# A change to a kernel

A Trainium2 kernel in raw Bass. Each change is traced through the code before it is run; then its result is given, and at the end why.

## The inputs

From the reference program:

~~~python
kernel_name = 'mk_conv_seq_d2_conv_nhwc384_r4_8acd6d'
~~~

The reference program's inputs, by name, type and shape:

~~~text
x: float32 [16, 16, 16, 96]
L0_conv_n1_g: float32 [96]
L0_conv_n1_b: float32 [96]
L0_conv_w_in: float32 [96, 192]
L0_conv_b_in: float32 [192]
L0_conv_k_conv: float32 [3, 3, 1, 192]
L0_conv_on_g: float32 [192]
L0_conv_on_b: float32 [192]
L0_conv_w_out: float32 [192, 96]
L0_conv_b_out: float32 [96]
L0_conv_n2_g: float32 [96]
L0_conv_n2_b: float32 [96]
L0_conv_w1: float32 [96, 384]
L0_conv_b1: float32 [384]
L0_conv_w2: float32 [384, 96]
L0_conv_b2: float32 [96]
L1_conv_norm1_scale: float32 [96]
L1_conv_norm1_bias: float32 [96]
L1_conv_Wu: float32 [96, 96]
L1_conv_bu: float32 [96]
L1_conv_Wg: float32 [96, 96]
L1_conv_bg: float32 [96]
L1_conv_A: float32 [96, 96]
L1_conv_norm2_scale: float32 [96]
L1_conv_norm2_bias: float32 [96]
L1_conv_mlp_w1: float32 [96, 384]
L1_conv_mlp_b1: float32 [384]
L1_conv_mlp_w2: float32 [384, 96]
L1_conv_mlp_b2: float32 [96]
~~~

## The kernel

This version passes the check below. Parts that the changes do not touch are left out, as marked.

~~~python
from contextlib import ExitStack
import concourse.bass as bass
from concourse import mybir
F32 = mybir.dt.float32
F32R = mybir.dt.float32r
ALU = mybir.AluOpType
ACT = mybir.ActivationFunctionType
IMAGES, SIDE, D = 16, 16, 96
INNER, HIDDEN, STEPS = 2 * D, 4 * D, 8
DECAY, GAIN = 0.6, 0.4
P = 128
TOKENS = SIDE * SIDE
TILES = IMAGES // 2
TILE = 2 * TOKENS
CHUNKS = TILE // P
HB = INNER - P
HJ = HIDDEN // P
ROW = SIDE + 2
IMG = (SIDE + 1) * ROW
BANK = 512
AT_A = BANK - IMG
AT_B = ROW + 2
TAPS = [(dy, dx) for dy in (-1, 0, 1) for dx in (-1, 0, 1)]
EPS0, EPS1 = 1e-5, 1e-6
QS = 2 * STEPS - 1
SEEDS = 2 * (STEPS - 1)
T_BANK = 0
V_BANK = 6
M1_BANK = (V_BANK, 7, 1)
REC_BANK = (4, 2, 5, 3)
PREP_LHS = 6
PREP_WIN = 11
PREP_WOUT = 15
PREP_BIAS0 = 18
PREP_BROW = 19
PREP_WOC = 22
PREP_W1 = 25
PREP_WUT = 28
PREP_BU = 29
PREP_BG = 30
PREP_ALL = PREP_BG + HJ
COLS = (["n1_g", "n1_b", "b_inA", "b_inB"] + [f"kA{t}" for t in range(9)] + [f"kB{t}" for t in range(9)]
# ... lines 43 to 47 left out
def tile_known(t):
    return not isinstance(t, int) or 0 <= t < TILES
def peeled(i, k):
    return isinstance(i, int) and i == k
def is_last(t):
    return peeled(t, TILES - 1)
def wait(engine, sem, count):
    if not isinstance(count, int) or count > 0:
        engine.wait_ge(sem, count)
def build(nc, x, cols_d, rows_d, w0_d, w1_d, mix_d, ident_d, out):
    x_d = x.rearrange("(t i p) f -> t p i f", i=2, p=P)
    out_d = out.rearrange("(t i p) f -> t p i f", i=2, p=P)
    with ExitStack() as ctx:
        def sb(name, cols, dt=F32, rows=P):
            return ctx.enter_context(nc.sbuf_tensor(name, [rows, cols], dt))
        def sem(name):
            return ctx.enter_context(nc.semaphore(name))
        pA = ctx.enter_context(nc.psum_tensor("pA", [P, 2 * BANK], F32))
        bank = {b: ctx.enter_context(nc.psum_tensor(f"bank{b}", [P, 512], F32)) for b in (0, 1, 4, 5, 6, 7)}
        bank[2], bank[3] = pA[:, 0:BANK], pA[:, BANK:2 * BANK]
# ... lines 68 to 84 left out
        a_i, a_half, wuT, wuai = sb("a_i", D), sb("a_half", D), sb("wuT", D), sb("wuai", D)
        bias = sb("bias", 16)
        brow = sb("brow", D)
        B = {n: bias[:, k:k + 1] for k, n in enumerate(
# ... lines 89 to 95 left out
        st2, var2, rs2, ng2 = sb("st2", 12), sb("var2", 4), sb("rs2", 4), sb("ng2", 4)
        stm, varm, rsm = sb("stm", 12), sb("varm", 4), sb("rsm", 4)
        st3, var3, rs3 = sb("st3", 12), sb("var3", 4), sb("rs3", 4)
        st4, var4, rs4 = sb("st4", 12), sb("var4", 4), sb("rs4", 4)
        power, minus = (sb(n, 4) for n in ("power", "minus"))
        xn1, xn2, xn3, xn4 = (sb(f"xn{k}", CHUNKS * D) for k in (1, 2, 3, 4))
        xc1, xc2, xc3, xc4 = (sb(f"xc{k}", TILE) for k in (1, 2, 3, 4))
        xh1, xh2, xh3, xh4 = (sb(f"xh{k}", TILE, F32R) for k in (1, 2, 3, 4))
        xl1, xl2, xl3, xl4 = (sb(f"xl{k}", TILE, F32R) for k in (1, 2, 3, 4))
        cA = [sb(f"cA{k}", (2 * SIDE + 1) * SIDE) for k in range(2)]
        cB = [sb(f"cB{k}", TOKENS) for k in range(2)]
        local = sb("local", 2 * 2 * INNER)
        mixed = sb("mixed", 2 * 2 * INNER)
        mcA, mcB = sb("mcA", TILE), sb("mcB", TOKENS)
        xb, x2 = sb("xb", CHUNKS * D), sb("x2", CHUNKS * D)
        hid = sb("hid", HJ * TILE)
        th, nu, vh, q, h8 = (sb(n, TILE) for n in ("th", "nu", "vh", "q", "h8"))
        x4, x4b, y = sb("x4", CHUNKS * D), sb("x4b", CHUNKS * D), sb("y", CHUNKS * D)
        hid1 = sb("hid1", HJ * TILE)
        s = {n: sem(n) for n in (
            "cols_loaded", "ident_loaded", "rows_loaded", "w0_loaded", "w0_rest_loaded", "mix_loaded",
            "w1_loaded", "ones_set", "pads_zero", "prep", "prep_psum", "prep_high", "prep_low",
            "x_loaded", "bn1_step", "var1_ready", "ln1_step", "xn1_ready", "trx_done", "x1_split", "x1_lo",
# ... lines 119 to 121 left out
            "hid_psum", "gelu_done", "w2_done", "x3_ready",
            "bn3_step", "var3_ready", "ln3_step", "xn3_ready", "tr3_done", "x3_split", "x3_lo", "ugv_psum",
            "ugv_ready", "bits_set", "seeded", "step_done", "q_ready", "h8_ready", "trh_done", "x4_ready",
            "bn4_step", "var4_ready", "ln4_step", "xn4_ready", "x4b_ready", "tr4_done", "x4_split", "x4_lo",
            "hid1_psum", "gelu1_done", "m2_done", "y_ready", "y_stored")}
        block = ctx.enter_context(nc.Block())
        def x_tile(t):
            return x_all[:, bass.ts(t, CHUNKS * D)]
        def half(h):
            return slice(h * TOKENS, (h + 1) * TOKENS)
        def rec(k, h):
            return bank[REC_BANK[2 * h + k % 2]][0:D, 0:TOKENS]
        def run(engine, body0, body1, turn, head=lambda i: None):
            for i in range(-2, 3):
                body0(i)
            for i in range(3, TILES - 2):
                body0(i)
            for i in range(TILES - 2, TILES + 1):
                body0(i)
                head(i)
            turn()
            body1(1)
            body1(2)
            for i in range(3, TILES - 2):
                body1(i)
            for i in range(TILES - 2, TILES + 2):
                body1(i)
        def ln2_bank(t):
            return bank[1 if t >= TILES - 2 else 0]
        def w_out_bank(t):
            return bank[1 if t >= TILES - 1 else 0]
        def vgu_bank(t):
            return (2, 3, T_BANK) if peeled(t, 0) else M1_BANK
# ... lines 155 to 161 left out
        def image(p, at):
            return p[:, at:at + SIDE * ROW].rearrange("c (r w) -> c r w", w=ROW)[:, :, 0:SIDE]
        @block.sync
        def _(sp):
            sp.dma_start(x_tile(0).rearrange("p (i f) -> p i f", i=2), x_d[0]).then_inc(s["x_loaded"], 16)
            sp.dma_start(w0[:, 0:W0_EARLY], w0_d[:, 0:W0_EARLY]).then_inc(s["w0_loaded"], 16)
            sp.dma_start(w0[:, W0_EARLY:], w0_d[:, W0_EARLY:]).then_inc(s["w0_rest_loaded"], 16)
            def load_x(t):
                sp.wait_ge(s["x_loaded"], 16 * t)
                sp.dma_start(x_tile(t).rearrange("p (i f) -> p i f", i=2), x_d[t]).then_inc(s["x_loaded"], 16)
            load_x(1)
            sp.dma_start(mix[:, :].rearrange("p (k n) -> p k n", k=2),
                         mix_d.rearrange("(k p) n -> p k n", p=P)).then_inc(s["mix_loaded"], 16)
            load_x(2)
            sp.dma_start(w1[:, :], w1_d).then_inc(s["w1_loaded"], 16)
            for t in range(3, TILES):
                load_x(t)
            for t in range(TILES):
                sp.wait_ge(s["y_ready"], t + 1)
                sp.dma_start(out_d[t], y[:, :].rearrange("p (i f) -> p i f", i=2)).then_inc(s["y_stored"], 16)
            sp.wait_ge(s["y_stored"], 16 * TILES)
        @block.gpsimd
        def _(pool):
# ... lines 185 to 189 left out
            pool.wait_ge(s["ones_set"], 3)
            def split_low(lo, v, hi):
                return pool.tensor_tensor(lo[0:D, :], v[0:D, :], hi[0:D, :].bitcast(F32), ALU.subtract)
            def inverse_std(rs, var, step):
                pool.tensor_tensor(rs[:, :], var[:, :], power[:, :], ALU.pow).then_inc(step, 1)
            def minus_mean(ng, st, step):
                pool.tensor_tensor(ng[:, :], st[:, 1:12:3], minus[:, :], ALU.mult).then_inc(step, 1)
            def normalize(xn, v, ng, rs, ready):
                for k in range(CHUNKS):
                    pool.tensor_scalar(xn[:, k * D:(k + 1) * D], v[:, k * D:(k + 1) * D], ng[:, k:k + 1],
                                       rs[:, k:k + 1], ALU.add, ALU.mult).then_inc(ready, 1)
            def add_row(res, v, row, ready):
                pool.tensor_tensor(res.rearrange("p (k c) -> p k c", c=D),
                                   v.rearrange("p (k c) -> p k c", c=D),
                                   row.unsqueeze(1).broadcast_to([P, CHUNKS, D]), ALU.add).then_inc(ready, 1)
            def setup2():
                for count, low, v, high in ((8, w3_l, w3_f, w3_h), (9, m1_l, m1_f, m1_h)):
# ... lines 207 to 209 left out
            def body0(i):
                n, f, c, m, g = i + 2, i + 1, i, i - 1, i - 2
                if tile_known(f):
                    pool.wait_ge(s["x1_split"], 2 * f + 2)
                    wait(pool, s["p_psum"], 2 * f)
                    split_low(xl1, xc1, xh1).then_inc(s["x1_lo"], 1)
                if tile_known(g):
                    add_row(x_tile(g), x2[:, :], rows[:, D:2 * D], s["x2b_ready"])
                if tile_known(n):
                    pool.wait_ge(s["var1_ready"], n + 1)
                    wait(pool, s["xn1_ready"], 4 * n)
                    inverse_std(rs1, var1, s["ln1_step"])
                if tile_known(g):
                    pool.wait_ge(s["x2_split"], 2 * g + 2)
                    wait(pool, s["hid_psum"], 3 * g)
                    split_low(xl2, xc2, xh2).then_inc(s["x2_lo"], 1)
                if tile_known(m):
                    pool.wait_ge(s["varm_ready"], m + 1)
                    inverse_std(rsm, varm, s["lnm_step"])
                    if peeled(i, 1):
                        setup2()
                    pool.wait_ge(s["var2_ready"], m + 1)
                    minus_mean(ng2, st2, s["ln2_step"])
                    inverse_std(rs2, var2, s["ln2_step"])
                    wait(pool, s["tr2_done"], m)
                    pool.wait_ge(s["ln2_step"], 2 * m + 2)
                if tile_known(c):
                    pool.wait_ge(s["x_loaded"], 16 * c + 16)
                    if peeled(i, 0):
                        pool.wait_ge(s["prep"], PREP_BROW)
                    wait(pool, s["x2_ready"], 4 * c)
                    add_row(xb[:, :], x_tile(c), brow[:, :], s["xb_ready"])
                if tile_known(m):
                    normalize(xn2, x2, ng2, rs2, s["xn2_ready"])
            def ln3_std(n):
                if tile_known(n):
                    pool.wait_ge(s["var3_ready"], n + 1)
                    wait(pool, s["xn3_ready"], 4 * n)
                    inverse_std(rs3, var3, s["ln3_step"])
            def ln3_low(f):
                if tile_known(f):
                    pool.wait_ge(s["x3_split"], 2 * f + 2)
                    wait(pool, s["ugv_psum"], 3 * f)
                    split_low(xl3, xc3, xh3).then_inc(s["x3_lo"], 1)
            def head(i):
                if i == TILES - 2:
                    ln3_std(0)
                if i == TILES - 1:
                    ln3_low(0)
                    ln3_std(1)
            def turn():
                body0(TILES + 1)
                ln3_low(1)
                ln3_std(2)
            def body1(i):
                n, f, m = i + 2, i + 1, i - 1
                if tile_known(m):
                    pool.wait_ge(s["var4_ready"], m + 1)
                    wait(pool, s["xn4_ready"], 4 * m)
                    inverse_std(rs4, var4, s["ln4_step"])
                ln3_std(n)
                ln3_low(f)
                if tile_known(m):
                    wait(pool, s["y_ready"], m)
                    add_row(x4b[:, :], x4[:, :], rows[:, 2 * D:3 * D], s["x4b_ready"])
                if tile_known(m) and not is_last(m):
                    pool.wait_ge(s["x4_split"], 2 * m + 2)
                    wait(pool, s["hid1_psum"], 3 * m)
                    split_low(xl4, xc4, xh4).then_inc(s["x4_lo"], 1)
            run(pool, body0, body1, turn, head)
        @block.scalar
        def _(act):
            act.dma_start(cols[:, :], cols_d).then_inc(s["cols_loaded"], 16)
            act.dma_start(ident[:, :], ident_d).then_inc(s["ident_loaded"], 16)
            act.dma_start(rows[:, :], rows_d.broadcast_to([P, 3 * D])).then_inc(s["rows_loaded"], 16)
            def split_high(xc, xh, src, done):
                act.activation(xc, src, ACT.Copy).then_inc(done, 1)
                act.activation(xh, src, ACT.Copy).then_inc(done, 1)
            def setup2():
                act.wait_ge(s["prep"], PREP_BG)
# ... lines 290 to 305 left out
                act.wait_ge(s["prep_high"], 7)
                act.activation(w3_h[0:D, :], w3_f[0:D, :], ACT.Copy).then_inc(s["prep_high"], 1)
                act.activation(m1_h[0:D, :], m1_f[0:D, :], ACT.Copy).then_inc(s["prep_high"], 1)
            def gelu0(g, banks):
                wait(act, s["w2_done"], g)
                for j in range(HJ):
                    act.wait_ge(s["hid_psum"], 3 * g + j + 1)
                    act.activation(hid[:, j * TILE:(j + 1) * TILE], bank[banks[j]][:, :], ACT.Gelu,
                                   bias=B[f"b1_{j}"]).then_inc(s["gelu_done"], 1)
            def split3(f):
                if tile_known(f):
                    act.wait_ge(s["tr3_done"], f + 1)
                    wait(act, s["x3_lo"], f)
                    wait(act, s["ugv_psum"], 3 * f)
                    split_high(xc3[0:D, :], xh3[0:D, :], bank[T_BANK][0:D, :], s["x3_split"])
            def normalize1(n):
                if not tile_known(n):
                    return
                act.wait_ge(s["ln1_step"], n + 1)
                act.wait_ge(s["x_loaded"], 16 * n + 16)
                wait(act, s["trx_done"], n)
                xt = x_tile(n)
                for k in range(CHUNKS):
                    act.activation(xn1[:, k * D:(k + 1) * D], xt[:, k * D:(k + 1) * D], ACT.Copy,
                                   scale=rs1[:, k:k + 1]).then_inc(s["xn1_ready"], 1)
            def first_taps(f):
# ... lines 332 to 338 left out
            def body0(i):
                n, f, m, g = i + 2, i + 1, i - 1, i - 2
                if tile_known(m):
                    for k in range(2):
                        if k == 0:
                            act.wait_ge(s["cT_done"], 2 * m + 2)
                            wait(act, s["mix_done"], 2 * m)
                        act.activation(local[:, k * 384:(k + 1) * 384], bank[4 + k][:, 0:384],
                                       ACT.Copy).then_inc(s["local_ready"], 1)
                if peeled(i, TILES):
                    split3(0)
                if tile_known(f):
                    act.wait_ge(s["trx_done"], f + 1)
                    wait(act, s["x1_lo"], f)
                    wait(act, s["p_psum"], 2 * f)
                    split_high(xc1[0:D, :].rearrange("c (i p a) -> c i a p", i=2, a=2),
                               xh1[0:D, :].rearrange("c (i p a) -> c i a p", i=2, a=2),
                               bank[0][0:D, :].rearrange("c (i a p) -> c i a p", i=2, a=2), s["x1_split"])
                if tile_known(m):
                    wait(act, s["mtr_done"], m)
                    wait(act, s["varm_ready"], m)
                    for a in range(2):
                        act.wait_ge(s["mix_done"], 2 * m + a + 1)
                        act.activation(mixed[:, a * 384:(a + 1) * 384], bank[4 + a][:, 0:384],
                                       ACT.Copy).then_inc(s["mixed_ready"], 1)
                if tile_known(g):
                    act.wait_ge(s["tr2_done"], g + 1)
                    wait(act, s["x2_lo"], g)
                    wait(act, s["hid_psum"], 3 * g)
                    split_high(xc2[0:D, :], xh2[0:D, :], ln2_bank(g)[0:D, :], s["x2_split"])
                if tile_known(m):
                    act.wait_ge(s["mtr_done"], m + 1)
                    wait(act, s["wout_done"], m)
                    act.activation(mcA[:, :], bank[4][:, :], ACT.Copy).then_inc(s["mc_ready"], 1)
                    act.activation(mcB[:, :], bank[5][:, 0:TOKENS], ACT.Copy).then_inc(s["mc_ready"], 1)
                first_w_in = peeled(i, -1)
                if first_w_in:
                    first_taps(f)
                else:
                    normalize1(n)
                if peeled(i, 1):
                    setup2()
                if peeled(i, TILES):
                    evac_ugv(0)
                    for k in range(2):
                        act.wait_ge(s["bits_set"], 2 * k + 2)
                        seed(0, k)
                if tile_known(g) and not is_last(g):
                    gelu0(g, (6, 7, 6))
                if not first_w_in:
                    first_taps(f)
                else:
                    normalize1(n)
            def evac_ugv(c):
                v_bank, g_bank, u_bank = vgu_bank(c)
                act.wait_ge(s["ugv_psum"], 3 * c + 1)
                wait(act, s["seeded"], SEEDS * c)
                act.activation(vh[0:D, :], bank[v_bank][0:D, :], ACT.Identity,
                               bias=B["v_half"][0:D]).then_inc(s["ugv_ready"], 1)
                act.wait_ge(s["ugv_psum"], 3 * c + 2)
                wait(act, s["q_ready"], QS * c)
                act.activation(th[0:D, :], bank[g_bank][0:D, :], ACT.Tanh, bias=B["g_half"][0:D],
                               scale=0.5).then_inc(s["ugv_ready"], 1)
                act.wait_ge(s["ugv_psum"], 3 * c + 3)
                wait(act, s["h8_ready"], c)
                act.activation(nu[0:D, :], bank[u_bank][0:D, :], ACT.Identity, bias=B["u_neg_half"][0:D],
                               scale=-0.5).then_inc(s["ugv_ready"], 1)
                act.wait_ge(s["ugv_ready"], 3 * c + 1)
            def seed(c, k):
                if tile_known(c):
                    for h in range(2):
                        if k != 1:
                            wait(act, s["q_ready"], QS * c + (2 * k - 2 + h if k else h - 1))
                        act.activation(rec(k, h), vh[0:D, half(h)], ACT.Copy).then_inc(s["seeded"], 1)
            def turn():
                seed(0, 2)
                seed(0, 3)
                body0(TILES + 1)
                seed(0, 4)
                split3(1)
                seed(0, 5)
                seed(0, 6)
                gelu0(TILES - 1, M1_BANK)
                act.preload_act_table(ACT.Gelu_apprx_tanh)
            def body1(i):
                f, c, m, g = i + 1, i, i - 1, i - 2
                def gelu(j):
                    if tile_known(g):
                        if j == 0:
                            wait(act, s["m2_done"], g)
                        act.wait_ge(s["hid1_psum"], 3 * g + j + 1)
                        act.activation(hid1[:, j * TILE:(j + 1) * TILE], bank[M1_BANK[j]][:, :],
                                       ACT.Gelu_apprx_tanh, bias=B[f"m1_{j}"]).then_inc(s["gelu1_done"], 1)
                if tile_known(c):
                    evac_ugv(c)
                seed(c, 0)
                seed(c, 1)
                gelu(0)
                gelu(1)
                seed(c, 2)
                gelu(2)
                seed(c, 3)
                split3(f)
                seed(c, 4)
                seed(c, 5)
                seed(c, 6)
                if tile_known(m):
                    act.wait_ge(s["tr4_done"], m + 1)
                    wait(act, s["x4_lo"], m)
                    wait(act, s["hid1_psum"], 3 * m)
                    split_high(xc4[0:D, :], xh4[0:D, :], bank[T_BANK][0:D, :], s["x4_split"])
            act.preload_act_table(ACT.Gelu)
            run(act, body0, body1, turn)
        @block.vector
        def _(dve):
            def pairs(v):
                return [v[:, 2 * a * D:2 * (a + 1) * D].rearrange("p (j c) -> p c j", j=2) for a in range(2)]
            def stats(st, var, sources, width, eps, step, ready, t, between):
                for a, v in enumerate(sources):
                    dve.bn_stats(st[:, 6 * a:6 * a + 6], v).then_inc(step, 1)
                between(0)
                dve.wait_ge(step, 2 * t + 2)
                between(1)
                dve.tensor_scalar(var[:, :], st[:, 2:12:3], 1.0 / width, eps, ALU.mult, ALU.add).then_inc(ready, 1)
            count = [0]
            def prep(instruction):
# ... lines 465 to 473 left out
            def w0s(name, n=P):
                return w0[0:n, W0[name][0]:W0[name][1]]
            def w1s(name, n=P):
                return w1[0:n, W1[name][0]:W1[name][1]]
# ... lines 478 to 526 left out
            def setup1():
                dve.wait_ge(s["w1_loaded"], 16)
                prep(dve.tensor_tensor(a_i[0:D, :], w1s("A", D), ident[0:D, 0:D], ALU.subtract))
                done = scaled(a_half[0:D, :], w1s("A", D), 0.5)
                dve.wait_ge(s["prep_psum"], 5)
                done = prep(dve.tensor_copy(wuT[0:D, :], bank[7][0:D, 0:D]))
                assert done == PREP_WUT
                dve.wait_ge(s["prep_psum"], 6)
                bu = prep(dve.tensor_tensor(B["u"][0:D], bank[6][0:D, 0:1], col("bu", D), ALU.add))
                assert bu == PREP_BU
                prep(dve.tensor_tensor(B["g"][0:D], bank[6][0:D, 1:2], col("bg", D), ALU.add))
                for j in range(HJ):
                    done = prep(dve.tensor_tensor(B[f"m1_{j}"], bank[6][:, 2 + j:3 + j], col(f"m1_{j}"),
                                                  ALU.add))
                assert done == PREP_ALL
            def residual3(e, psum):
                dve.wait_ge(s["x2b_ready"], e + 1)
                dve.wait_ge(s["w2_done"], e + 1)
                dve.tensor_tensor(x_tile(e), psum[:, 0:384], x_tile(e), ALU.add).then_inc(s["x3_ready"], 1)
            def normalize(xn, v, st, rs, ready):
                for k in range(CHUNKS):
                    dve.tensor_scalar(xn[:, k * D:(k + 1) * D], v[:, k * D:(k + 1) * D],
                                      st[:, 3 * k + 1:3 * k + 2], rs[:, k:k + 1],
                                      ALU.subtract, ALU.mult).then_inc(ready, 1)
            def ln3_stats(n, between=lambda h: None):
                dve.wait_ge(s["x3_ready"], n + 1)
                wait(dve, s["ln3_step"], n)
                wait(dve, s["xn3_ready"], 4 * n)
                stats(st3, var3, pairs(x_tile(n)), D, EPS1, s["bn3_step"], s["var3_ready"], n, between)
            def ln3_normalize(n):
                if tile_known(n):
                    dve.wait_ge(s["ln3_step"], n + 1)
                    wait(dve, s["tr3_done"], n)
                    normalize(xn3, x_tile(n), st3, rs3, s["xn3_ready"])
            def head(i):
                if i == TILES - 2:
                    ln3_stats(0)
                if i == TILES - 1:
                    ln3_normalize(0)
                    ln3_stats(1)
            def body0(i):
                n, c, m, e = i + 2, i, i - 1, i - 3
                def tap(k, groups=(0, 1)):
                    if not tile_known(c):
                        return
                    for grp in groups:
                        acc, src = tap_views(c, k)[grp]
                        if k == 1:
                            dve.wait_ge(s["tap0_done"], 2 * c + 1 + grp)
                        else:
                            dve.wait_ge(s["conv_step"], 16 * c + 2 * k - 3 + grp)
                        dve.scalar_tensor_tensor(out=acc, in0=src, scalar=col(f"k{'AB'[grp]}{k}"), in1=acc,
                                                 op0=ALU.mult, op1=ALU.add).then_inc(s["conv_step"], 1)
                if peeled(i, -1):
                    setup_w_in()
                if tile_known(n):
                    dve.wait_ge(s["x_loaded"], 16 * n + 16)
                    wait(dve, s["ln1_step"], n)
                    stats(st1, var1, pairs(x_tile(n)), D, EPS0, s["bn1_step"], s["var1_ready"], n,
                          between=lambda grp: tap(1, [grp]))
                else:
                    tap(1)
                if peeled(i, -1):
                    setup0()
                tap(2)
                tap(3)
                if tile_known(e):
                    residual3(e, bank[7])
                if peeled(i, 1):
                    setup1()
                tap(4)
                if tile_known(m):
                    dve.wait_ge(s["mixed_ready"], 2 * m + 2)
                    wait(dve, s["lnm_step"], m)
                    halves = [mixed[:, a * 2 * INNER:(a + 1) * 2 * INNER].rearrange("p (j c) -> p c j", j=2)
                              for a in range(2)]
                    stats(stm, varm, halves, INNER, EPS0, s["bnm_step"], s["varm_ready"], m,
                          between=lambda grp: tap(5, [grp]))
                else:
                    tap(5)
                tap(6)
# ... lines 608 to 610 left out
                if tile_known(m):
# ... lines 612 to 616 left out
                    for k in range(CHUNKS):
                        dve.scalar_tensor_tensor(out=x2[:, k * D:(k + 1) * D], in0=w_out_bank(m)[:, k * D:(k + 1) * D],
                                                 scalar=rsm[:, 2 * (k % 2) + k // 2:2 * (k % 2) + k // 2 + 1], in1=xb[:, k * D:(k + 1) * D],
                                                 op0=ALU.mult, op1=ALU.add).then_inc(s["x2_ready"], 1)
                    tap(8, [0])
                    wait(dve, s["ln2_step"], 2 * m)
                    dve.wait_ge(s["x2_ready"], 4 * m + 4)
                    stats(st2, var2, pairs(x2), D, EPS0, s["bn2_step"], s["var2_ready"], m,
                          between=lambda grp: tap(8, [1]) if grp else None)
                else:
                    tap(8)
            def step(c, k, halves=(0, 1)):
                if tile_known(c):
                    for h in halves:
                        dve.wait_ge(s["step_done"], SEEDS * c + 2 * k + h + 1)
                        dve.scalar_tensor_tensor(out=q[0:D, half(h)], in0=th[0:D, half(h)], scalar=1.0,
                                                 in1=rec(k, h), op0=ALU.add, op1=ALU.mult)\
                           .then_inc(s["q_ready"], 1)
            def first_q(c):
                dve.wait_ge(s["ugv_ready"], 3 * c + 3)
                dve.scalar_tensor_tensor(out=q[0:D, :], in0=th[0:D, :], scalar=1.0, in1=nu[0:D, :],
                                         op0=ALU.add, op1=ALU.mult).then_inc(s["q_ready"], 1)
            def last_h(c):
                wait(dve, s["trh_done"], c)
                dve.wait_ge(s["q_ready"], QS * c + QS)
                dve.scalar_tensor_tensor(out=h8[0:D, :], in0=nu[0:D, :], scalar=-2.0, in1=q[0:D, :],
                                         op0=ALU.mult, op1=ALU.add).then_inc(s["h8_ready"], 1)
            def turn():
                first_q(0)
                for k in range(3):
                    step(0, k)
                residual3(TILES - 2, bank[7])
                step(0, 3)
                step(0, 4)
                ln3_stats(2, between=lambda h: step(0, 5, [h]))
                step(0, 6)
                last_h(0)
                residual3(TILES - 1, bank[T_BANK])
                ln3_normalize(2)
            def body1(i):
                n, c, m, g = i + 2, i, i - 1, i - 2
                if tile_known(c):
                    first_q(c)
                if tile_known(m):
                    dve.wait_ge(s["trh_done"], m + 1)
                    wait(dve, s["xn4_ready"], 4 * m)
                    wait(dve, s["x4b_ready"], m)
                    dve.tensor_tensor(x4[:, :], bank[T_BANK][:, 0:384], x_tile(m), ALU.add)\
                       .then_inc(s["x4_ready"], 1)
                    wait(dve, s["ln4_step"], m)
                    dve.wait_ge(s["x4_ready"], m + 1)
                    stats(st4, var4, pairs(x4), D, EPS1, s["bn4_step"], s["var4_ready"], m,
                          between=lambda h: step(c, 0, [h]))
                else:
                    step(c, 0)
                step(c, 1)
                if tile_known(n):
                    ln3_stats(n, between=lambda h: step(c, 2, [h]))
                else:
                    step(c, 2)
                step(c, 3)
                if tile_known(m):
                    dve.wait_ge(s["ln4_step"], m + 1)
                    wait(dve, s["tr4_done"], m)
                    normalize(xn4, x4, st4, rs4, s["xn4_ready"])
                step(c, 4)
                if is_last(m):
                    dve.wait_ge(s["x4_split"], 2 * m + 2)
                    dve.wait_ge(s["hid1_psum"], 3 * m)
                    dve.tensor_tensor(xl4[0:D, :], xc4[0:D, :], xh4[0:D, :].bitcast(F32), ALU.subtract)\
                       .then_inc(s["x4_lo"], 1)
                if tile_known(g):
                    dve.wait_ge(s["x4b_ready"], g + 1)
                    wait(dve, s["y_stored"], 16 * g)
                    dve.wait_ge(s["m2_done"], g + 1)
                    dve.tensor_tensor(y[:, :], bank[V_BANK][:, 0:384], x4b[:, :], ALU.add)\
                       .then_inc(s["y_ready"], 1)
                step(c, 5)
                ln3_normalize(n)
                step(c, 6)
                if tile_known(c):
                    last_h(c)
            run(dve, body0, body1, turn, head)
        @block.tensor
        def _(pe):
            def wc0(name, lo=0, hi=None, n=P):
                a, b = W0[name]
                return w0[0:n, a + lo:b if hi is None else a + hi]
            def wc1(name, lo=0, hi=None, n=P):
                a, b = W1[name]
                return w1[0:n, a + lo:b if hi is None else a + hi]
            def setup_bias():
# ... lines 709 to 716 left out
                pe.matmul(bank[5][0:D + 1, 3 * P - HB:3 * P], lhs_bB[0:HB, :], ident[0:HB, 0:HB], start=False,
                          stop=True, skip_group_check=True).then_inc(s["prep_psum"], 1)
                pe.wait_ge(s["w0_rest_loaded"], 16)
                for j in range(HJ):
# ... lines 721 to 731 left out
            def setup1():
                pe.wait_ge(s["w1_loaded"], 16)
                pe.transpose(bank[7][0:D, 0:D], wc1("Wu", n=D), ident[0:D, 0:D]).then_inc(s["prep_psum"], 1)
                pe.matmul(bank[6][0:D, 0:1], wc1("Wu", n=D), col("c3", D), start=True, stop=True)
                pe.matmul(bank[6][0:D, 1:2], wc1("Wg", n=D), col("c3", D), start=True, stop=True)
                for j in range(HJ):
                    last = pe.matmul(bank[6][:, 2 + j:3 + j], wc1("m1", j * P, (j + 1) * P, D), col("c4", D),
                                     start=True, stop=True)
                last.then_inc(s["prep_psum"], 1)
# ... lines 741 to 745 left out
            def transposes(dst, src, done):
                for k in range(CHUNKS):
                    last = pe.transpose(dst[0:D, k * P:(k + 1) * P], src[:, k * D:(k + 1) * D], ident[:, :])
                last.then_inc(done, 1)
            def three_passes(dst, wh, wl, xh, xl, first=True, last=True):
                pe.matmul(dst, wh, xh, start=first, stop=False)
                pe.matmul(dst, wh, xl, start=False, stop=False)
                return pe.matmul(dst, wl, xh, start=False, stop=last)
            def mlp1(g, j, psum):
                if j == 0:
                    pe.wait_ge(s["x2_lo"], g + 1)
                    pe.wait_ge(s["x2_split"], 2 * g + 2)
                    wait(pe, s["gelu_done"], 3 * g)
                w = slice(P * j, P * (j + 1))
                three_passes(psum[:, :], w1_h[0:D, w], w1_l[0:D, w], xh2[0:D, :], xl2[0:D, :])\
                    .then_inc(s["hid_psum"], 1)
            def mlp2(e, j, psum):
                pe.wait_ge(s["gelu_done"], 3 * e + max(j + 1, 2))
                for k in range(CHUNKS):
                    last = pe.matmul(psum[:, k * D:(k + 1) * D],
                                     hid[:, j * TILE + k * P:j * TILE + (k + 1) * P],
                                     wc0("w2", j * D, (j + 1) * D), start=(j == 0 and k == 0),
                                     stop=(j == HJ - 1), skip_group_check=True)
                if j == HJ - 1:
                    last.then_inc(s["w2_done"], 1)
            def ln3_transposes(f):
                pe.wait_ge(s["xn3_ready"], 4 * f + 4)
                if peeled(f, 1):
                    pe.wait_ge(s["ugv_ready"], 3)
                else:
                    wait(pe, s["x4_ready"], f - 1)
                transposes(bank[T_BANK], xn3, s["tr3_done"])
            def ugv(f, k):
                if k == 0:
                    pe.wait_ge(s["x3_lo"], f + 1)
                    pe.wait_ge(s["x3_split"], 2 * f + 2)
                    if peeled(f, 0):
                        pe.wait_ge(s["conv_step"], 16 * TILES)
                    else:
                        wait(pe, s["y_ready"], f - 2)
                w = slice((2, 1, 0)[k] * D, ((2, 1, 0)[k] + 1) * D)
                three_passes(bank[vgu_bank(f)[k]][0:D, :], w3_h[0:D, w], w3_l[0:D, w],
                             xh3[0:D, :], xl3[0:D, :]).then_inc(s["ugv_psum"], 1)
            def ln2_transposes(g):
                pe.wait_ge(s["xn2_ready"], 4 * g + 4)
# ... lines 791 to 796 left out
            def set_bits():
                for k in range(2):
                    if k == 0:
                        pe.wait_ge(s["mc_ready"], 2 * TILES)
                    else:
                        pe.wait_ge(s["ugv_ready"], 2)
                    for h in range(2):
                        pe.matmul(rec(k, h), a_half[0:D, :], xc1[0:D, half(h)], start=True, stop=True)\
                          .then_inc(s["bits_set"], 1)
            def rec_step(c, k):
                if tile_known(c):
                    for h in range(2):
                        pe.wait_ge(s["seeded"], SEEDS * c + 2 * k + h + 1)
                        pe.wait_ge(s["q_ready"], QS * c + max(2 * k + h, 1))
                        pe.matmul(rec(k, h), a_half[0:D, :], q[0:D, half(h)], start=False, stop=True,
                                  skip_group_check=True).then_inc(s["step_done"], 1)
            def w_in(f):
                pe.wait_ge(s["x1_lo"], f + 1)
                pe.wait_ge(s["x1_split"], 2 * f + 2)
                if f == 0:
                    pe.wait_ge(s["prep"], PREP_WIN)
# ... lines 818 to 918 left out
            def turn():
                last = TILES - 1
                rec_step(0, 0)
                mlp2(last - 1, 0, bank[7])
                rec_step(0, 1)
                mlp2(last - 1, 1, bank[7])
                rec_step(0, 2)
                mlp2(last - 1, 2, bank[7])
                ln2_transposes(last)
                rec_step(0, 3)
                ln3_transposes(1)
                rec_step(0, 4)
                mlp1(last, 0, bank[M1_BANK[0]])
                pe.wait_ge(s["x3_ready"], last)
                mlp1(last, 1, bank[M1_BANK[1]])
                rec_step(0, 5)
                mlp1(last, 2, bank[M1_BANK[2]])
                mlp2(last, 0, bank[T_BANK])
                rec_step(0, 6)
                mlp2(last, 1, bank[T_BANK])
                mlp2(last, 2, bank[T_BANK])
                for k in range(3):
                    ugv(1, k)
            def ln4_transposes(m):
                pe.wait_ge(s["xn4_ready"], 4 * m + 4)
                pe.wait_ge(s["x4_ready"], m + 1)
                if tile_known(m + 2):
                    pe.wait_ge(s["x3_split"], 2 * (m + 2) + 2)
                transposes(bank[T_BANK], xn4, s["tr4_done"])
            def body1(i):
                f, c, m, g = i + 1, i, i - 1, i - 2
                def m1(j):
                    if tile_known(g):
                        if j == 0:
                            pe.wait_ge(s["x4_lo"], g + 1)
                            pe.wait_ge(s["x4_split"], 2 * g + 2)
                        if tile_known(c):
                            pe.wait_ge(s["ugv_ready"], 3 * c + j + 1)
                        elif j == 0:
                            pe.wait_ge(s["y_ready"], g)
                        w = slice(P * j, P * (j + 1))
                        three_passes(bank[M1_BANK[j]][:, :], m1_h[0:D, w], m1_l[0:D, w],
                                     xh4[0:D, :], xl4[0:D, :]).then_inc(s["hid1_psum"], 1)
                def m2(j):
                    if tile_known(g):
                        pe.wait_ge(s["gelu1_done"], 3 * g + j + 1)
                        for k in range(CHUNKS):
                            last = pe.matmul(bank[V_BANK][:, k * D:(k + 1) * D],
                                             hid1[:, j * TILE + k * P:j * TILE + (k + 1) * P],
                                             wc1("m2", j * D, (j + 1) * D), start=(j == 0 and k == 0),
                                             stop=(j == HJ - 1), skip_group_check=True)
                        if j == HJ - 1:
                            last.then_inc(s["m2_done"], 1)
                if tile_known(m):
                    pe.wait_ge(s["h8_ready"], m + 1)
                    if peeled(m, 0):
                        pe.wait_ge(s["x3_ready"], TILES)
                    else:
                        pe.wait_ge(s["x4_split"], 2 * m)
                    for k in range(CHUNKS):
                        last = pe.transpose(bank[T_BANK][:, k * D:(k + 1) * D], h8[0:D, k * P:(k + 1) * P],
                                            ident[0:D, 0:D])
                    last.then_inc(s["trh_done"], 1)
                m1(0)
                m1(1)
                rec_step(c, 0)
                m1(2)
                rec_step(c, 1)
                if tile_known(f):
                    ln3_transposes(f)
                m2(0)
                rec_step(c, 2)
                m2(1)
                rec_step(c, 3)
                if is_last(m):
                    ln4_transposes(m)
                m2(2)
                rec_step(c, 4)
                if tile_known(m) and not is_last(m):
                    ln4_transposes(m)
                rec_step(c, 5)
                if tile_known(f):
                    ugv(f, 0)
                rec_step(c, 6)
                if tile_known(f):
                    ugv(f, 1)
                    ugv(f, 2)
            run(pe, body0, body1, turn)
VECTORS = {
# ... lines 1008 to 1010 left out
def kernel(**inputs):
# ... lines 1012 to 1016 left out
    def put(name, v):
        cols[:len(v), COLS.index(name)] = v
# ... lines 1019 to 1055 left out
    args = [nc.dram_tensor(f"in_{n}", v.shape, F32, kind="ExternalInput").ap() for n, v in arrays.items()]
    out = nc.dram_tensor("out", (IMAGES * P, 2 * D), F32, kind="ExternalOutput").ap()
# ... lines 1058 to 1061 left out
~~~

## The check

Each version is built for the chip and then run in the instruction-level simulator with its race detector on. The run must end, and the outputs must be finite and agree with the reference within bounds. A version can fail by a data race, a semaphore race, a deadlock, NaN or inf, wrong values, a read of memory that it has not written, or a refusal by the build. The simulator fills memory that was never written with NaN and refuses most reads of bytes that still belong to an earlier tile.

## Change 1, to the kernel above

~~~diff
--- before.py
+++ after.py
@@ -99,7 +99,7 @@
         st4, var4, rs4 = sb("st4", 12), sb("var4", 4), sb("rs4", 4)
         power, minus = (sb(n, 4) for n in ("power", "minus"))
         xn1, xn2, xn3, xn4 = (sb(f"xn{k}", CHUNKS * D) for k in (1, 2, 3, 4))
-        xc1, xc2, xc3, xc4 = (sb(f"xc{k}", TILE) for k in (1, 2, 3, 4))
+        xc1, xc2 = (sb(f"xc{k}", TILE) for k in (1, 2))
         xh1, xh2, xh3, xh4 = (sb(f"xh{k}", TILE, F32R) for k in (1, 2, 3, 4))
         xl1, xl2, xl3, xl4 = (sb(f"xl{k}", TILE, F32R) for k in (1, 2, 3, 4))
         cA = [sb(f"cA{k}", (2 * SIDE + 1) * SIDE) for k in range(2)]
@@ -109,7 +109,8 @@
         mcA, mcB = sb("mcA", TILE), sb("mcB", TOKENS)
         xb, x2 = sb("xb", CHUNKS * D), sb("x2", CHUNKS * D)
         hid = sb("hid", HJ * TILE)
-        th, nu, vh, q, h8 = (sb(n, TILE) for n in ("th", "nu", "vh", "q", "h8"))
+        th, nu, vh = ([sb(f"{n}{k}", TILE) for k in range(2)] for n in ("th", "nu", "vh"))
+        q, h8 = sb("q", TILE), sb("h8", TILE)
         x4, x4b, y = sb("x4", CHUNKS * D), sb("x4b", CHUNKS * D), sb("y", CHUNKS * D)
         hid1 = sb("hid1", HJ * TILE)
         s = {n: sem(n) for n in (
@@ -246,20 +247,13 @@
                     pool.wait_ge(s["var3_ready"], n + 1)
                     wait(pool, s["xn3_ready"], 4 * n)
                     inverse_std(rs3, var3, s["ln3_step"])
-            def ln3_low(f):
-                if tile_known(f):
-                    pool.wait_ge(s["x3_split"], 2 * f + 2)
-                    wait(pool, s["ugv_psum"], 3 * f)
-                    split_low(xl3, xc3, xh3).then_inc(s["x3_lo"], 1)
             def head(i):
                 if i == TILES - 2:
                     ln3_std(0)
                 if i == TILES - 1:
-                    ln3_low(0)
                     ln3_std(1)
             def turn():
                 body0(TILES + 1)
-                ln3_low(1)
                 ln3_std(2)
             def body1(i):
                 n, f, m = i + 2, i + 1, i - 1
@@ -268,14 +262,9 @@
                     wait(pool, s["xn4_ready"], 4 * m)
                     inverse_std(rs4, var4, s["ln4_step"])
                 ln3_std(n)
-                ln3_low(f)
                 if tile_known(m):
                     wait(pool, s["y_ready"], m)
                     add_row(x4b[:, :], x4[:, :], rows[:, 2 * D:3 * D], s["x4b_ready"])
-                if tile_known(m) and not is_last(m):
-                    pool.wait_ge(s["x4_split"], 2 * m + 2)
-                    wait(pool, s["hid1_psum"], 3 * m)
-                    split_low(xl4, xc4, xh4).then_inc(s["x4_lo"], 1)
             run(pool, body0, body1, turn, head)
         @block.scalar
         def _(act):
@@ -317,7 +306,7 @@
                     act.wait_ge(s["tr3_done"], f + 1)
                     wait(act, s["x3_lo"], f)
                     wait(act, s["ugv_psum"], 3 * f)
-                    split_high(xc3[0:D, :], xh3[0:D, :], bank[T_BANK][0:D, :], s["x3_split"])
+                    act.activation(xh3[0:D, :], bank[T_BANK][0:D, :], ACT.Copy).then_inc(s["x3_split"], 1)
             def normalize1(n):
                 if not tile_known(n):
                     return
@@ -392,16 +381,16 @@
             def evac_ugv(c):
                 v_bank, g_bank, u_bank = vgu_bank(c)
                 act.wait_ge(s["ugv_psum"], 3 * c + 1)
-                wait(act, s["seeded"], SEEDS * c)
-                act.activation(vh[0:D, :], bank[v_bank][0:D, :], ACT.Identity,
+                wait(act, s["seeded"], SEEDS * (c - 1))
+                act.activation(vh[c % 2][0:D, :], bank[v_bank][0:D, :], ACT.Identity,
                                bias=B["v_half"][0:D]).then_inc(s["ugv_ready"], 1)
                 act.wait_ge(s["ugv_psum"], 3 * c + 2)
-                wait(act, s["q_ready"], QS * c)
-                act.activation(th[0:D, :], bank[g_bank][0:D, :], ACT.Tanh, bias=B["g_half"][0:D],
+                wait(act, s["q_ready"], QS * (c - 1))
+                act.activation(th[c % 2][0:D, :], bank[g_bank][0:D, :], ACT.Tanh, bias=B["g_half"][0:D],
                                scale=0.5).then_inc(s["ugv_ready"], 1)
                 act.wait_ge(s["ugv_psum"], 3 * c + 3)
-                wait(act, s["h8_ready"], c)
-                act.activation(nu[0:D, :], bank[u_bank][0:D, :], ACT.Identity, bias=B["u_neg_half"][0:D],
+                wait(act, s["h8_ready"], 2 * (c - 1))
+                act.activation(nu[c % 2][0:D, :], bank[u_bank][0:D, :], ACT.Identity, bias=B["u_neg_half"][0:D],
                                scale=-0.5).then_inc(s["ugv_ready"], 1)
                 act.wait_ge(s["ugv_ready"], 3 * c + 1)
             def seed(c, k):
@@ -409,7 +398,7 @@
                     for h in range(2):
                         if k != 1:
                             wait(act, s["q_ready"], QS * c + (2 * k - 2 + h if k else h - 1))
-                        act.activation(rec(k, h), vh[0:D, half(h)], ACT.Copy).then_inc(s["seeded"], 1)
+                        act.activation(rec(k, h), vh[c % 2][0:D, half(h)], ACT.Copy).then_inc(s["seeded"], 1)
             def turn():
                 seed(0, 2)
                 seed(0, 3)
@@ -441,12 +430,12 @@
                 split3(f)
                 seed(c, 4)
                 seed(c, 5)
-                seed(c, 6)
                 if tile_known(m):
                     act.wait_ge(s["tr4_done"], m + 1)
                     wait(act, s["x4_lo"], m)
                     wait(act, s["hid1_psum"], 3 * m)
-                    split_high(xc4[0:D, :], xh4[0:D, :], bank[T_BANK][0:D, :], s["x4_split"])
+                    act.activation(xh4[0:D, :], bank[T_BANK][0:D, :], ACT.Copy).then_inc(s["x4_split"], 1)
+                seed(c, 6)
             act.preload_act_table(ACT.Gelu)
             run(act, body0, body1, turn)
         @block.vector
@@ -558,6 +547,18 @@
                     dve.wait_ge(s["ln3_step"], n + 1)
                     wait(dve, s["tr3_done"], n)
                     normalize(xn3, x_tile(n), st3, rs3, s["xn3_ready"])
+            def ln3_low(f):
+                if tile_known(f):
+                    dve.wait_ge(s["x3_split"], f + 1)
+                    wait(dve, s["ugv_psum"], 3 * f)
+                    dve.tensor_tensor(xl3[0:D, :], bank[T_BANK][0:D, :], xh3[0:D, :].bitcast(F32), ALU.subtract)\
+                       .then_inc(s["x3_lo"], 1)
+            def ln4_low(m):
+                if tile_known(m):
+                    dve.wait_ge(s["x4_split"], m + 1)
+                    wait(dve, s["hid1_psum"], 3 * m)
+                    dve.tensor_tensor(xl4[0:D, :], bank[T_BANK][0:D, :], xh4[0:D, :].bitcast(F32), ALU.subtract)\
+                       .then_inc(s["x4_lo"], 1)
             def head(i):
                 if i == TILES - 2:
                     ln3_stats(0)
@@ -592,6 +593,8 @@
                 tap(3)
                 if tile_known(e):
                     residual3(e, bank[7])
+                if peeled(i, TILES):
+                    ln3_low(0)
                 if peeled(i, 1):
                     setup1()
                 tap(4)
@@ -629,18 +632,20 @@
                 if tile_known(c):
                     for h in halves:
                         dve.wait_ge(s["step_done"], SEEDS * c + 2 * k + h + 1)
-                        dve.scalar_tensor_tensor(out=q[0:D, half(h)], in0=th[0:D, half(h)], scalar=1.0,
+                        dve.scalar_tensor_tensor(out=q[0:D, half(h)], in0=th[c % 2][0:D, half(h)], scalar=1.0,
                                                  in1=rec(k, h), op0=ALU.add, op1=ALU.mult)\
                            .then_inc(s["q_ready"], 1)
             def first_q(c):
                 dve.wait_ge(s["ugv_ready"], 3 * c + 3)
-                dve.scalar_tensor_tensor(out=q[0:D, :], in0=th[0:D, :], scalar=1.0, in1=nu[0:D, :],
+                dve.scalar_tensor_tensor(out=q[0:D, :], in0=th[c % 2][0:D, :], scalar=1.0, in1=nu[c % 2][0:D, :],
                                          op0=ALU.add, op1=ALU.mult).then_inc(s["q_ready"], 1)
             def last_h(c):
                 wait(dve, s["trh_done"], c)
-                dve.wait_ge(s["q_ready"], QS * c + QS)
-                dve.scalar_tensor_tensor(out=h8[0:D, :], in0=nu[0:D, :], scalar=-2.0, in1=q[0:D, :],
-                                         op0=ALU.mult, op1=ALU.add).then_inc(s["h8_ready"], 1)
+                for h in range(2):
+                    dve.wait_ge(s["q_ready"], QS * c + QS - 1 + h)
+                    dve.scalar_tensor_tensor(out=h8[0:D, half(h)], in0=nu[c % 2][0:D, half(h)], scalar=-2.0,
+                                             in1=q[0:D, half(h)], op0=ALU.mult, op1=ALU.add)\
+                       .then_inc(s["h8_ready"], 1)
             def turn():
                 first_q(0)
                 for k in range(3):
@@ -649,12 +654,12 @@
                 step(0, 3)
                 step(0, 4)
                 ln3_stats(2, between=lambda h: step(0, 5, [h]))
+                ln3_low(1)
                 step(0, 6)
                 last_h(0)
                 residual3(TILES - 1, bank[T_BANK])
-                ln3_normalize(2)
             def body1(i):
-                n, c, m, g = i + 2, i, i - 1, i - 2
+                n, f, c, m, g = i + 2, i + 1, i, i - 1, i - 2
                 if tile_known(c):
                     first_q(c)
                 if tile_known(m):
@@ -669,22 +674,18 @@
                           between=lambda h: step(c, 0, [h]))
                 else:
                     step(c, 0)
+                ln3_normalize(f)
                 step(c, 1)
-                if tile_known(n):
-                    ln3_stats(n, between=lambda h: step(c, 2, [h]))
-                else:
-                    step(c, 2)
-                step(c, 3)
+                step(c, 2)
                 if tile_known(m):
                     dve.wait_ge(s["ln4_step"], m + 1)
                     wait(dve, s["tr4_done"], m)
                     normalize(xn4, x4, st4, rs4, s["xn4_ready"])
+                step(c, 3)
+                if tile_known(n):
+                    ln3_stats(n)
+                ln3_low(f)
                 step(c, 4)
-                if is_last(m):
-                    dve.wait_ge(s["x4_split"], 2 * m + 2)
-                    dve.wait_ge(s["hid1_psum"], 3 * m)
-                    dve.tensor_tensor(xl4[0:D, :], xc4[0:D, :], xh4[0:D, :].bitcast(F32), ALU.subtract)\
-                       .then_inc(s["x4_lo"], 1)
                 if tile_known(g):
                     dve.wait_ge(s["x4b_ready"], g + 1)
                     wait(dve, s["y_stored"], 16 * g)
@@ -692,7 +693,7 @@
                     dve.tensor_tensor(y[:, :], bank[V_BANK][:, 0:384], x4b[:, :], ALU.add)\
                        .then_inc(s["y_ready"], 1)
                 step(c, 5)
-                ln3_normalize(n)
+                ln4_low(m)
                 step(c, 6)
                 if tile_known(c):
                     last_h(c)
@@ -778,7 +779,6 @@
             def ugv(f, k):
                 if k == 0:
                     pe.wait_ge(s["x3_lo"], f + 1)
-                    pe.wait_ge(s["x3_split"], 2 * f + 2)
                     if peeled(f, 0):
                         pe.wait_ge(s["conv_step"], 16 * TILES)
                     else:
@@ -933,6 +933,7 @@
                 mlp1(last, 1, bank[M1_BANK[1]])
                 rec_step(0, 5)
                 mlp1(last, 2, bank[M1_BANK[2]])
+                pe.wait_ge(s["x3_lo"], 2)
                 mlp2(last, 0, bank[T_BANK])
                 rec_step(0, 6)
                 mlp2(last, 1, bank[T_BANK])
@@ -943,7 +944,7 @@
                 pe.wait_ge(s["xn4_ready"], 4 * m + 4)
                 pe.wait_ge(s["x4_ready"], m + 1)
                 if tile_known(m + 2):
-                    pe.wait_ge(s["x3_split"], 2 * (m + 2) + 2)
+                    pe.wait_ge(s["x3_lo"], m + 3)
                 transposes(bank[T_BANK], xn4, s["tr4_done"])
             def body1(i):
                 f, c, m, g = i + 1, i, i - 1, i - 2
@@ -951,7 +952,6 @@
                     if tile_known(g):
                         if j == 0:
                             pe.wait_ge(s["x4_lo"], g + 1)
-                            pe.wait_ge(s["x4_split"], 2 * g + 2)
                         if tile_known(c):
                             pe.wait_ge(s["ugv_ready"], 3 * c + j + 1)
                         elif j == 0:
@@ -969,17 +969,18 @@
                                              stop=(j == HJ - 1), skip_group_check=True)
                         if j == HJ - 1:
                             last.then_inc(s["m2_done"], 1)
-                if tile_known(m):
-                    pe.wait_ge(s["h8_ready"], m + 1)
+                m1(0)
+                if tile_known(m):
                     if peeled(m, 0):
                         pe.wait_ge(s["x3_ready"], TILES)
                     else:
-                        pe.wait_ge(s["x4_split"], 2 * m)
+                        pe.wait_ge(s["x4_lo"], m)
                     for k in range(CHUNKS):
+                        if k % 2 == 0:
+                            pe.wait_ge(s["h8_ready"], 2 * m + 1 + k // 2)
                         last = pe.transpose(bank[T_BANK][:, k * D:(k + 1) * D], h8[0:D, k * P:(k + 1) * P],
                                             ident[0:D, 0:D])
                     last.then_inc(s["trh_done"], 1)
-                m1(0)
                 m1(1)
                 rec_step(c, 0)
                 m1(2)
~~~

### Trace

1. Hunks in order.
- `xc3`, `xc4` go; `th`, `nu`, `vh` become pairs indexed by `c % 2`.
- Pool loses `ln3_low` and the x4 low split, with their waits on `x3_split`, `ugv_psum`, `x4_split`, `hid1_psum`.
- ACT `split3` and the x4 split write only `xh3`/`xh4`; `x3_split`, `x4_split` now rise by 1 per tile.
- `evac_ugv` waits are loosened by one tile; `h8_ready` counts 2 per tile; `seed(c, 6)` follows the x4 split.
- DVE gains `ln3_low`, `ln4_low`, reading `bank[T_BANK]`; `last_h` is halved; `ln3_normalize` moves to `f`; `ln3_stats` and the x4 normalize move.
- PE: `x3_split`/`x4_split` waits become `x3_lo`/`x4_lo`; `m1(0)` precedes the h8 transposes.

2. Space and names. Two 2 KiB tiles leave, three arrive: +2 KiB per partition. Lines are left out, so no total can be formed, but the growth is small. No printed use of `xc3`/`xc4` remains, and every printed `th`/`nu`/`vh` is indexed.

3. Is the new DVE operation legal? `dve.tensor_tensor(xl3[0:D, :], bank[T_BANK][0:D, :], xh3[0:D, :].bitcast(F32), ...)` has one PSUM input and one SBUF input. The Trainium skill's PSUM page allows VectorE at most one PSUM tensor input, so the limit is kept. Output is SBUF, 512 columns, and all operands start at partition 0.

4. Do the pairs survive the looser waits? At c=2, `vh[0]` was last read by the seeds of tile 0: 14 seeds, and the wait is `SEEDS * (c - 1)` = 14. `th[0]`: tile 0 ends at `q_ready` 15, wait 15. `nu[0]`: `last_h(0)` ends at `h8_ready` 2, wait 2. At c=7 the values are 84, 90, 12, exactly the end of tile 5. c=0 and 1 write fresh buffers. The old waits also held back seeds: `seed(c, 0)` still waits `q_ready` 15c-1+h, the last reads of the parity-0 banks, after parity 1's. Closed by that wait.

5. Halved h8. `step(c, 6, h)` brings `q_ready` to 15c+14+h; `QS * c + QS - 1 + h` matches each half. PE waits `2 * m + 1 + k // 2` before chunks 0 and 2: columns 0-255 after the first half, 256-511 after the second. Overwriting h8 waits `trh_done` c. Counts agree.

6. T_BANK users in a middle trip, i=3 (c=3, f=4, m=2). The h8 transposes wait `x4_lo` 2, so `ln4_low(1)` has read the bank; ACT's read precedes it through `x4_split` 2. DVE reads for x4; `ln3_transposes(4)` waits `x4_ready` 3. ACT writes `xh3`, `x3_split` 5; DVE waits 5 and subtracts; `ln4_transposes(2)` waits `x3_lo` 5. Then ACT, `x4_split` 3, and DVE `ln4_low(2)`. ACT and DVE never read the bank together, as that PSUM page demands. Each handover has a semaphore.

7. `xh`/`xl` reuse. `split3(f)` waits `x3_lo` f and `ugv_psum` 3f; `ln3_low` waits `ugv_psum` 3f. The x4 pair is guarded by `x4_lo` m and `hid1_psum` 3m. Consumers wait only on lo, which itself follows the high half. Ordered.

8. Moved LN3 work. At i=3, `ln3_normalize(4)` uses `st3` from `ln3_stats(4)` at i=2. `ln3_stats(5)` then waits `xn3_ready` 20, which is tile 4's normalization, so `st3` is not overwritten early. Pool's `ln3_std(5)` waits the same 20. At i=1 the stats of tile 2 came from `turn`, with `ln3_std(2)` in Pool's turn. The tile 1 normalization is not printed (608 to 616 are left out).

9. Can body1 deadlock? `split3(f)` follows seed 3 (needs step 1) and gelu 2 (needs `m1(2)`, after `rec_step 0`). `tr3` follows `rec_step 1` and needs the normalization after step 0. `ln3_low` before step 4 therefore gets its input. `ln4_transposes` after `rec_step 4` needs xn4 (after step 2) and `x3_lo` (before step 4), both available. ACT takes seed 5, then the x4 split; `ln4_low` follows step 5; seed 6 follows, then `rec_step 6`. `ugv(f, 0)` needs `y_ready` i-1, produced between steps 4 and 5, whose `m2_done` precedes `rec_step 4`. The chain advances.

10. `m1(0)` before the h8 transposes: it needs `x4_lo` g+1 from the previous trip and `ugv_ready` 3c+1 from `evac_ugv(c)`. That evacuation needs PE's `ugv` of the previous trip, and otherwise only tile c-2. The x4 addition that waits on `trh_done` is not among these. Bank 6 is evacuated by that wait. No loop.

11. The turn. DVE `ln3_low(0)` at body0(8) waits `x3_split` 1; ACT's `split3(0)` comes before its mixed evacuations, and the next visible DVE job there waits `mixed_ready` 16, so DVE is not held from anything ACT needs first on the printed lines. The placing of PE's tile 0 transposes is left out. In `turn`, `split3(1)` needs `tr3_done` 2, after `rec_step 3`; seed 5 follows, `rec_step 5`, then `ln3_low(1)` after step 5. PE's new `x3_lo` 2 wait stands after `rec_step 5` and before `mlp2(last, 0, bank[T_BANK])`, so it is met and protects the bank. Step 6 then needs `gelu_done` 23, and ACT's gelu follows seed 6, which needs only step 4. The turn drains.

12. Last trips. i=7: no tr3, and `ln4_transposes(6)` waits `x4_ready` 7. i=8: `m1(0)` (g=6) waits `y_ready` 6, from i=7; `ln4_transposes(7)` is early, `ln4_low(7)` waits `x4_split` 8 and `hid1_psum` 21. i=9: `m1(0)` waits `x4_lo` 8 and `y_ready` 7, the last y comes out, `y_ready` 8. All printed old `2 * f + 2` thresholds for the x3 and x4 splits were rewritten, and `x4_lo` has one incrementing engine now.

13. Weighing. No fault found on the printed lines. The riskiest new access is DVE's read of T_BANK in `ln3_low`/`ln4_low`; it is closed by `pe.wait_ge(s["x3_lo"], f + 1)` in `ugv`, `pe.wait_ge(s["x3_lo"], m + 3)`, `pe.wait_ge(s["x3_lo"], 2)` and `pe.wait_ge(s["x4_lo"], m)`. What remains is the left-out body0 part of PE. The forecast is a pass.

Verdict before the run: it passes the check (chance of passing: 87 in 100).

### Result

The version failed with a data race.

~~~text
RaceCondition: Single-core race (core 0)
WRITE(q) without proper synchronization with prior op READ(q) which is DVE instruction #307, but this WRITE is only synchronized with DVE instructions through #306.
Prior Instruction I-1712 : DVE TensorScalarPtr wait:S[q_ready]>=14 out=[dt.float32@h8_set:[[512, 96], [1, 256]]] in=[dt.float32@nu0_set:[[512, 96], [1, 256]], -2, dt.float32@q_set:[[512, 96], [1, 256]]] op0=AluOpType.mult reverse0=False op1=AluOpType.add reverse1=False apply_transpose=False is_tensor_scalar_addr=False is_scalar_tensor_tensor=True is_tensor_tensor_scan=False negate_second_output=False  update:S[h8_ready]++1
Current Instruction I-1719 : DVE TensorScalarPtr wait:S[ugv_ready]>=6 out=[dt.float32@q_set:[[512, 96], [1, 512]]] in=[dt.float32@th1_set:[[512, 96], [1, 512]], 1, dt.float32@nu1_set:[[512, 96], [1, 512]]] op0=AluOpType.add reverse0=False op1=AluOpType.mult reverse1=False apply_transpose=False is_tensor_scalar_addr=False is_scalar_tensor_tensor=True is_tensor_tensor_scan=False negate_second_output=False  update:S[q_ready]++1
~~~

## Trying a fix

The current instruction, waiting `ugv_ready` >= 6, is `first_q(1)`, which overwrites all of `q`. The prior one, DVE #307 waiting `q_ready` >= 14, is the first half of `last_h(0)`, still reading `q`; the write's ordering reaches only #306. Before the change, `evac_ugv(1)` waited `h8_ready` 1 before its last `ugv_ready` increment, so that wait also covered `last_h(0)`. The looser `2 * (c - 1)` protects the `nu` pair but is 0 at c=1, and always trails `last_h(c - 1)`. Being on one engine does not order the write. The repair tried here supplies both `h8_ready` increments of every earlier tile: `2 * c` in `first_q`. Restoring ACT's stricter wait would also do, but would tie the doubled `nu` to the preceding tile again. The other printed reuses examined keep their own waits.

~~~diff
--- before.py
+++ after.py
@@ -638,4 +638,5 @@
             def first_q(c):
                 dve.wait_ge(s["ugv_ready"], 3 * c + 3)
+                wait(dve, s["h8_ready"], 2 * c)
                 dve.scalar_tensor_tensor(out=q[0:D, :], in0=th[c % 2][0:D, :], scalar=1.0, in1=nu[c % 2][0:D, :],
                                          op0=ALU.add, op1=ALU.mult).then_inc(s["q_ready"], 1)
~~~

At c=1 the new count is 2, both halves of `last_h(0)`; at c=7 it is 14. Those increments precede `first_q(c)` on DVE and need nothing after it, so no circular wait arises; c=0 skips the wait. No buffer is added. The remaining risk is a second race in the moved `T_BANK`, LN3 or LN4 work that the early stop hid, though the printed handovers recount cleanly. A pass is likely. Chance of passing: 88 in 100.

The patched version passed the check.

The run confirms that the added wait ends the reported race with no deadlock or further failure in this check; the patched version was not run on a chip. The patch cures the fault: `first_q(c)` now follows `last_h(c - 1)` by semaphore. ACT's looser waits and the doubled tiles stay. A wait on `h8_ready` at the end of `last_h`, there with the count `2 * c + 2`, would also serve. Neither that nor the ACT repair was run; the ACT wait would need the count `2 * c`, since each tile now raises `h8_ready` twice.

## Why change 1 failed

The rule comes from the message: on DVE, queue order alone does not count as order in this check. Before the change that order reached DVE through ACT, whose wait guarded `nu` in name and `q` in effect. Chip harm is unsettled: the Trainium skill's VectorE page measures same-engine stale read-after-write, while this is a write after a read.

The trace in hindsight. The gap is in step 4. Its counts hold, but it tested the looser waits only against the buffers they visibly guard ("`nu[0]`: `last_h(0)` ends at `h8_ready` 2") and asked of the rest only about seeds. Step 5 counted `h8_ready` for PE without asking which later instruction writes `q`, the other input of `last_h`.

It was assumed that a wait protects only the tile written after it. The printed diff shows `q, h8 = sb("q", TILE), sb("h8", TILE)` still single and `first_q` with only the `ugv_ready` wait. Asking which DVE wait after `last_h(0)` and up to `first_q(1)` follows `h8_ready` would have found none on the printed lines: `residual3` waits on `x2b_ready` and `w2_done`, and `first_q(1)` on `ugv_ready` 6. The patched version puts the missing wait there.

Step 13 ranked the T_BANK reads riskiest, although new semaphore waits guard them. Its "What remains is the left-out body0 part of PE" was false: the race stands on printed DVE and ACT lines. On recount the space growth of step 2, the `xn3_ready` 20 of step 8 and the `gelu_done` 23 of step 11 hold.

To carry over. When a wait is loosened or removed, here because its own buffer was doubled, follow the semaphore it feeds to other engines and check every buffer whose reuse relied on it, here the single `q`. On DVE, queue order alone does not satisfy this checker.
